# A change to a kernel

A Trainium2 kernel in Tile. Each change is traced through the code before it is run; then its result is given, and at the end why.

## The inputs

The reference program's inputs, by name, type and shape:

~~~text
L0_attn_x: float32 [1, 1024, 512]
L0_attn_Wq: float32 [4096, 512]
L0_attn_Wk: float32 [1024, 512]
L0_attn_Wv: float32 [1024, 512]
L0_attn_Wo: float32 [512, 4096]
L0_attn_q_norm_w: float32 [128]
L0_attn_k_norm_w: float32 [128]
L0_ffn_gate_w: int32 [512, 1792]
L0_ffn_gate_z: int32 [4, 1792]
L0_ffn_gate_s: float32 [4, 1792]
L0_ffn_up_w: int32 [512, 1792]
L0_ffn_up_z: int32 [4, 1792]
L0_ffn_up_s: float32 [4, 1792]
L0_ffn_down_w: int32 [1792, 512]
L0_ffn_down_z: int32 [14, 512]
L0_ffn_down_s: float32 [14, 512]
~~~

## The kernel

This version passes the check below.

~~~python
import math
from contextlib import ExitStack
import numpy as np
import concourse.bass as bass
import concourse.tile as tile
from concourse import mybir
from concourse.masks import make_identity
from concourse._compat import with_exitstack
F32 = mybir.dt.float32
F32R = mybir.dt.float32r
F16 = mybir.dt.float16
BF16 = mybir.dt.bfloat16
I32 = mybir.dt.int32
AF = mybir.ActivationFunctionType
ALU = mybir.AluOpType
AX = mybir.AxisListType
PSUM = bass.MemoryType.PSUM
DRAM = bass.MemoryType.DRAM
P = 128
S = 1024
DM = 512
H = 32
HKV = 8
NH = 4
HD = 128
FF = 1792
NI = FF // P
NT = S // P
HT = NT // 2
KT = DM // P
WARM = 40
QB = 256
NQT = QB // P
MAGIC = 0x5F3759DF
Q_SCALE = 2.0**11
P_SCALE = 2.0**14
V_SCALE = 2.0**14
X_SCALE = 2.0**4
W_SCALE = 2.0**14
FIRST_ORDER = ((3,), (2,), (1,), (0,))
ORDER = ((2,), (3,), (0,), (1,))
LAST_ORDER = ((2,), (3,), (1,), (0,))
AV_LAG = 9
KEYS_STEP = 4
VALUES_STEP = 24
LAST_ROOTS = {1: 24, 0: 36}
LAST_PAIRS = {4: 46, 5: 78, 6: 110, 7: 142, 2: 174, 3: 221, 0: 224, 1: 229}
LAST_QUERIES = {4: 217, 5: 219, 6: 225, 7: 227, 2: 233, 3: 235, 0: 241, 1: 243}
WO_SPLIT = 6
WO_SCALE = 8
WO_LOAD = 10
GATE_LOADS = [211, 219, 235, 251]
GATE_SUMS = [227, 235, 251, 259]
PF_BUFS = 5
P16_BUFS = 5
OH_BUFS = 8
_START = 2 ** (-(2 ** (-(math.log2(H) - 3))))
SLOPES = np.array([_START * _START**i for i in range(H)], dtype=np.float32)
STEEPER = [float(SLOPES[i]) / float(SLOPES[NH - 1]) for i in range(NH)]
@with_exitstack
def attention_gated_by_ffn_kernel(ctx, tc, x, gu_w, gu_z, gu_s, dn_w, dn_z, dn_s, wq, wkv, wo, qnw, knw, out):
    nc = tc.nc
    ve, se, ge, te, sp = nc.vector, nc.scalar, nc.gpsimd, nc.tensor, nc.sync
    const = ctx.enter_context(tc.tile_pool(name="const", bufs=1))
    dram = ctx.enter_context(tc.tile_pool(name="scratch", bufs=1, space=DRAM))
    psum = []
    def ps2(name):
        return psum[0].tile([P, 2, 512], F32, tag="s", name=name)
    def ps1(tag, name):
        return psum[0].tile([P, 512], F32, tag=tag, name=name)
    def rsqrt_seed(v, y):
        ve.tensor_scalar(y.bitcast(I32), v.bitcast(I32), 1, None, ALU.logical_shift_right)
        ve.tensor_scalar(y.bitcast(I32), y.bitcast(I32), -1, MAGIC, ALU.mult, ALU.add)
    def rsqrt(pool, v, y, name, meanwhile):
        t = pool.tile([P, v.shape[1]], F32, name=f"{name}_t")
        se.activation(y, v, AF.Sqrt)
        meanwhile()
        ve.reciprocal(y, y)
        ve.scalar_tensor_tensor(t, v, -0.5, y, ALU.mult, ALU.mult)
        ve.tensor_tensor(t, t, y, ALU.mult)
        ve.scalar_tensor_tensor(y, t, 1.5, y, ALU.add, ALU.mult)
    def split_r(src, hi, lo, meanwhile=lambda: None):
        se.copy(hi, src)
        meanwhile()
        ve.tensor_tensor(lo, src, hi.bitcast(F32) if hi.dtype == F32R else hi, ALU.subtract)
    def mm3(ps, lhs, rhs, first, last):
        (lh, ll), (rh, rl) = lhs, rhs
        te.matmul(ps, lhsT=lh, rhs=rh, start=first, stop=False)
        te.matmul(ps, lhsT=lh, rhs=rl, start=False, stop=False)
        te.matmul(ps, lhsT=ll, rhs=rh, start=False, stop=last)
    ident = const.tile([P, P], F32, name="ident")
    make_identity(nc, ident)
    ones_bf = const.tile([P, P], BF16, name="ones_bf")
    ve.memset(ones_bf, 1.0)
    rv = const.tile([P, HKV], F32, name="rv")
    swo = const.tile([P, HKV], F32, name="swo")
    swo16 = const.tile([P, HKV], BF16, name="swo16")
    sg = const.tile([P, HKV], F32, name="sg")
    isg = const.tile([P, HKV], F32, name="isg")
    rvs = const.tile([P, HKV], F32, name="rvs")
    wn = const.tile([P, HD], F32, name="wn")
    cs = const.tile([P, NH], F32, name="cs")
    rc = const.tile([P, 1], F32, name="rc")
    eps = const.tile([P, 3 * HKV // 2, NH], F32, name="eps")
    steep = const.tile([P, NH], F32, name="steep")
    for i in range(NH):
        ve.memset(steep[:, i : i + 1], (STEEPER[i] / Q_SCALE) ** 2)
    gsT = const.tile([P, NI, 2, KT], F32, name="gsT")
    kd = [dram.tile([P, 2, NT, 2 * HD], F16, name=f"kd{i}") for i in range(HKV // 2)]
    vd = [dram.tile([P, NT, 2 * HD], F16, name=f"vd{g}") for g in range(HKV)]
    qd = [dram.tile([NT, P, 2 * NH * HD], F16, name=f"qd{g}") for g in range(HKV)]
    ald = [dram.tile([1, 2 * HD], F32, name=f"ald{i}") for i in range(HKV // 2)]
    gd = dram.tile([NT, P, DM], F32, name="gd")
    left = ExitStack()
    xp = left.enter_context(tc.tile_pool(name="xnT", bufs=1))
    xth = xp.tile([P, KT, S], F16, name="xth")
    xtl = xp.tile([P, KT, S], F16, name="xtl")
    wp = left.enter_context(tc.tile_pool(name="w", bufs=1))
    wide = ctx.enter_context(tc.tile_pool(name="wide", bufs=2, side="right"))
    ffn = ExitStack()
    fp = ffn.enter_context(tc.tile_pool(name="ffn", bufs=1, side="right"))
    h = fp.tile([P, NI, S], F32, name="h")
    gp = ffn.enter_context(tc.tile_pool(name="gu", bufs=2, side="right"))
    fpsum = ffn.enter_context(tc.tile_pool(name="ffn_psum", bufs=4, space=PSUM))
    def pair(name):
        return fpsum.tile([P, 2, 512], F32, tag="pair", name=name)
    gu_raw, gu_int = {}, {}
    z16 = gp.tile([NI, KT * 256], F16, name="z16", bufs=1)
    pick = gp.tile([NI, NI, P], F16, name="pick", bufs=1)
    def gu_zeros():
        zt = gp.tile([NI, KT, 256], I32, tag="wi", name="zt", bufs=3)
        sp.dma_start(zt, gu_z.rearrange("k n c -> n k c"))
        se.copy(pick, ident[:NI, :NI].unsqueeze(2).to_broadcast([NI, NI, P]))
        se.copy(z16, zt.rearrange("n k c -> n (k c)"))
    def gu_load(it):
        wi = gp.tile([P, KT, 256], I32, tag="wi", name=f"gui{it}", bufs=3)
        if it:
            sp.dma_start(wi, gu_w[it])
        else:
            for m in range(2):
                sp.dma_start(wi[:, :, m * P : m * P + P], gu_w[it][:, :, m * P : m * P + P])
        gu_raw[it] = wi
    def gu_spread(it):
        ps = pair(f"z_ps{it}")
        for k in range(2):
            te.matmul(ps[:, k, :], lhsT=pick[:, it, :], rhs=z16[:, k * 512 : k * 512 + 512], start=True, stop=True)
        gu_raw[it, "z"] = ps.rearrange("p a c -> p (a c)").rearrange("p (k c) -> p k c", k=KT)
    def gu_subtract(it, m=None):
        if it not in gu_int:
            gu_int[it] = gp.tile([P, KT, 256], F16, tag="wq", name=f"guq{it}", bufs=3)
        c = slice(0, 256) if m is None else slice(m * P, m * P + P)
        ve.tensor_tensor(gu_int[it][:, :, c], gu_raw[it][:, :, c], gu_raw[it, "z"][:, :, c], ALU.subtract)
    gu_sums, behind = {}, ([], [])
    def gu_scaled(unit, m, j, ps):
        it, tb = unit
        w = ps.shape[1]
        if j == 0:
            if tb is None or m == 0:
                tag = m if tb is None else (it + tb + 1) % 2
                two = gu_sums[unit, "tile"] = gp.tile([P, 2, S], F32, tag=("gs", "us")[tag], name=f"g{m}_{it}_{tb}")
            else:
                two = gu_sums[unit, "tile"][:, :, 512:]
            for i in range(2):
                gu_sums[unit, m, 2 * i] = two[:, i, :w]
        a = gu_sums[unit, m, j - j % 2]
        scale = gsT[:, it, m, j : j + 1]
        if j % 2 == 0:
            se.activation(a, ps, AF.Copy, scale=scale)
        else:
            ve.scalar_tensor_tensor(a, ps, scale, a, ALU.mult, ALU.add)
    def gu_first(m, banks):
        two = gp.tile([P, 2, S], F32, tag=("gs", "us")[m], name=f"g{m}_first")
        parts = [two[:, 0, :512], two[:, 1, :512], two[:, 0, 512:]]
        for j, a in enumerate(parts):
            se.activation(a, banks[j], AF.Copy, scale=gsT[:, 0, m, j : j + 1])
        gu_sums[(0, 0), m, 0] = parts[0]
        def rest():
            a, b, c = parts
            ve.scalar_tensor_tensor(c, banks[3], gsT[:, 0, m, 3:4], c, ALU.mult, ALU.add)
            ge.tensor_tensor(a, a, b, ALU.add)
            ge.tensor_tensor(a, a, c, ALU.add)
        return rest
    def gu_total(unit, m):
        a = gu_sums[unit, m, 0]
        ge.tensor_tensor(a, a, gu_sums.pop((unit, m, 2)), ALU.add)
    def gu_gate(unit):
        a = gu_sums[unit, 0, 0]
        se.activation(a, a, AF.Silu)
    def gu_h(unit):
        it, tb = unit
        cols = slice(0, S) if tb is None else slice(tb * 512, tb * 512 + 512)
        engine = ge if tb is None and it % 2 else ve
        engine.tensor_tensor(h[:, it, cols], gu_sums.pop((unit, 0, 0)), gu_sums.pop((unit, 1, 0)), ALU.mult)
    def gu_finish(k):
        if behind[k]:
            (gu_gate, gu_h)[k](behind[k].pop(0))
    def gu_unit(it, tb, subtract=None, first=False, halfway=lambda: None, finish=True, meanwhile=lambda: None, total=True):
        unit = (it, tb)
        w = gu_int[it]
        rest = []
        if subtract is not None and tb is not None:
            gu_spread(subtract)
        for m in range(2):
            ws = slice(m * P, m * P + P)
            banks = {}
            for j in range(KT):
                if tb is None:
                    banks[j] = pair(f"gu_ps{it}_{m}_{j}")
                    for x in (xth, xtl):
                        for k in range(2):
                            te.matmul(
                                banks[j][:, k, :], lhsT=w[:, j, ws], rhs=x[:, j, k * 512 : k * 512 + 512], start=x is xth, stop=x is xtl
                            )
                    banks[j] = banks[j].rearrange("p a c -> p (a c)")
                else:
                    if j % 2 == 0:
                        both = pair(f"gu_ps{it}_{tb}_{m}_{j}")
                    banks[j] = both[:, j % 2, :]
                    if not (first and m == 0):
                        for x in (xth, xtl):
                            te.matmul(
                                banks[j], lhsT=w[:, j, ws], rhs=x[:, j, tb * 512 : tb * 512 + 512], start=x is xth, stop=x is xtl
                            )
                    elif j == KT - 1:
                        for c in (0, 256):
                            for x in (xth, xtl):
                                for i in range(KT):
                                    te.matmul(
                                        banks[i][:, c : c + 256], lhsT=w[:, i, ws], rhs=x[:, i, c : c + 256], start=x is xth, stop=x is xtl
                                    )
                if tb is None:
                    gu_scaled(unit, m, j, banks[j])
                elif j % 2 and not first:
                    for i in (j - 1, j):
                        gu_scaled(unit, m, i, banks[i])
                if j == 0 and finish and tb is None:
                    gu_finish(m)
                    if total and m == 1:
                        gu_total(unit, 0)
                if m == 0 and j == (1 if tb is not None else 0) and subtract is not None:
                    if tb is None:
                        gu_spread(subtract)
                    gu_subtract(subtract)
                    if subtract + 3 < NI:
                        gu_load(subtract + 3)
                if m == 0 and j == 1 and tb is None:
                    meanwhile()
            if first:
                rest.append(gu_first(m, banks))
            elif total and not (tb is None and m == 0):
                gu_total(unit, m)
            for _ in range(finish if tb is not None else 0):
                gu_finish(m)
            if m == 0:
                halfway()
        for k in range(2):
            behind[k].append(unit)
        return rest
    mv = [const.tile([P, HT, 2], F32, name=f"mv{i}") for i in range(2)]
    rstd, xs, xn, xt_ps, st = {}, {}, {}, {}, {}
    def ln_load(t):
        if t < HT:
            xs[t] = gp.tile([P, DM], F32, tag="dsi" if t % 2 else "dzi", name=f"xs{t}")
        else:
            k = t - HT
            xs[t] = h[:, NI - 2 + k // 2, (k % 2) * DM : (k % 2 + 1) * DM]
        sp.dma_start(xs[t], x[t * P : (t + 1) * P, :])
    def ln_stats(t):
        st[t] = const.tile([P, 6], F32, tag="st", name=f"st{t}", bufs=3)
        ve.bn_stats(st[t], xs[t])
    def ln_moments(t):
        ve.bn_aggr(mv[t // HT][:, t % HT, :], st.pop(t))
    def ln_rstd(half, meanwhile=lambda: None):
        var = const.tile([P, HT], F32, name=f"var{half}")
        ve.tensor_scalar(var, mv[half][:, :, 1], 1e-5, 1.0 / X_SCALE**2, ALU.add, ALU.mult)
        rstd[half] = const.tile([P, HT], F32, name=f"rstd{half}")
        rsqrt(const, var, rstd[half], f"ln{half}", meanwhile)
    def ln_norm(t):
        half, r = divmod(t, HT)
        xn[t] = gp.tile([P, DM], F32, tag="hl" if t % 2 else "hh", name=f"xn{t}", bufs=3)
        if t in (HT, HT + 1):
            if t == HT:
                shift = const.tile([P, HT], F32, name="shift")
                ve.scalar_tensor_tensor(shift, mv[half][:, :, 0], -1.0, rstd[half], ALU.mult, ALU.mult)
                xn["shift"] = shift
            se.activation(xn[t], xs[t], AF.Identity, bias=xn["shift"][:, r : r + 1], scale=rstd[half][:, r : r + 1])
            return
        ve.tensor_scalar(xn[t], xs[t], mv[half][:, r, 0:1], rstd[half][:, r : r + 1], ALU.subtract, ALU.mult)
    def ln_transpose(t):
        xt_ps[t] = pair(f"xt_ps{t}")[:, 0, :].rearrange("p (j c) -> p j c", j=KT)
        for j in range(KT):
            te.transpose(xt_ps[t][:, j, :], xn[t][:, j * P : j * P + P], ident)
    def ln_split(t):
        cols = slice(t * P, (t + 1) * P)
        split_r(xt_ps[t], xth[:, :, cols], xtl[:, :, cols])
    sp.dma_start(gsT, gu_s.rearrange("p n m k -> p (n m k)"))
    ve.tensor_scalar(gsT, gsT, 1.0 / X_SCALE, None, ALU.mult)
    for t in range(HT):
        ln_load(t)
        if t == 1:
            gu_zeros()
    gu_load(0)
    for t in range(HT, NT):
        ln_load(t)
    gu_load(1)
    gu_load(2)
    warm = pair("warm")[:, 0, :]
    for i in range(WARM):
        te.transpose(warm[:, :P], ident, ident)
    gu_spread(0)
    for t in range(HT):
        ln_stats(t)
        if t:
            ln_moments(t - 1)
    ln_moments(HT - 1)
    ln_rstd(0, lambda: gu_subtract(0, 0))
    for t in range(HT):
        ln_norm(t)
        ln_transpose(t)
    gu_subtract(0, 1)
    for t in range(HT):
        ln_split(t)
    for it in (1, 2):
        gu_spread(it)
        gu_subtract(it)
    for it in (3, 4, 5):
        gu_load(it)
    rest = gu_unit(0, 0, first=True, finish=False)
    for t in range(HT, NT):
        ln_stats(t)
        if t > HT:
            ln_moments(t - 1)
    ln_moments(NT - 1)
    ln_rstd(1)
    for t in range(HT, NT):
        ln_norm(t)
    for f in rest:
        f()
    gu_unit(1, 0, finish=False)
    for t in range(HT, NT):
        ln_transpose(t)
        ln_split(t)
    gu_unit(2, 0, finish=2)
    gu_unit(0, 1, finish=1)
    gu_unit(1, 1, finish=1)
    gu_unit(2, 1, 3, finish=1)
    dn_raw, dn_w_hl, dn_h_hl = {}, {}, {}
    def dn_load(it):
        if it % 2 == 0:
            wi = gp.tile([P, 2, DM], I32, tag="wi", name=f"dni{it}", bufs=3)
            sp.dma_start(wi, dn_w[it * P : (it + 2) * P, :].rearrange("(t p) c -> p t c", p=P))
            dn_raw["pair"] = (wi, wi.bitcast(F32))
        zi = gp.tile([P, DM], I32, tag="dzi", name=f"dnz{it}")
        si = gp.tile([P, DM], F32, tag="dsi", name=f"dns{it}")
        sp.dma_start(zi, dn_z[it].partition_broadcast(P))
        sp.dma_start(si, dn_s[it].partition_broadcast(P))
        dn_raw[it] = tuple(w[:, it % 2, :] for w in dn_raw["pair"]) + (zi, si)
    def dn_dequant(it, engine=ge):
        wi, wf, zi, si = dn_raw[it]
        ve.tensor_tensor(wf, wi, zi, ALU.subtract)
        engine.tensor_tensor(wf, wf, si, ALU.mult)
    def dn_split_w(it):
        if it % 2 == 0:
            wh = gp.tile([P, 2, DM], F32R, tag="wq", name=f"dnh{it}", bufs=3)
            wl = gp.tile([P, 2, DM], F32R, tag="dwl", name=f"dnl{it}")
            dn_w_hl["pair"] = (wh, wl)
        dn_w_hl[it] = tuple(w[:, it % 2, :] for w in dn_w_hl["pair"])
        split_r(dn_raw.pop(it)[1], *dn_w_hl[it])
    def dn_split_h(it, tb):
        hh = gp.tile([P, 512], F32R, tag="hh", name=f"hh{it}_{tb}", bufs=3)
        hl = gp.tile([P, 512], F32R, tag="hl", name=f"hl{it}_{tb}", bufs=3)
        split_r(h[:, it, tb * 512 : tb * 512 + 512], hh, hl)
        dn_h_hl[it, tb] = (hh, hl)
    wo_raw = {}
    def wo_squares_load(g):
        wo_raw[g] = gp.tile([P, NH, DM], F32, tag=("gs", "us")[g % 2], name=f"wo_sq{g}")
        sp.dma_start(wo_raw[g], wo[g * NH * HD : (g + 1) * NH * HD, :].rearrange("(i p) c -> p i c", p=P))
    def wo_squares(g):
        w = wo_raw.pop(g).rearrange("p i c -> p (i c)")
        se.activation(w, w, AF.Square, accum_out=swo[:, g : g + 1])
    qwb = wp.tile([P, HD], F32, name="qwb")
    kwb = wp.tile([P, HD], F32, name="kwb")
    wm = wp.tile([P, 1], F32, name="wm")
    def norm_weights():
        sp.dma_start(qwb, qnw.partition_broadcast(P))
        sp.dma_start(kwb, knw.partition_broadcast(P))
        ve.tensor_tensor(wn, qwb, kwb, ALU.mult)
        ve.tensor_reduce(wm, wn, AX.X, ALU.max, apply_absolute_value=True)
        ve.tensor_scalar(wm, wm, 1e-5, None, ALU.max)
        for i in range(NH):
            ve.tensor_scalar(cs[:, i : i + 1], wm, STEEPER[i] / (Q_SCALE * Q_SCALE * math.sqrt(HD)), None, ALU.mult)
        ve.reciprocal(rc, cs[:, NH - 1 : NH])
        ve.reciprocal(wm, wm)
        ve.tensor_scalar(wn, wn, wm, -Q_SCALE, ALU.mult, ALU.mult)
    clock, finishing = [0], {}
    def finish_step():
        for f in finishing.pop(clock[0], ()):
            f()
        clock[0] += 1
    def defer(steps, f):
        finishing.setdefault(clock[0] + steps, []).append(f)
    def spare(k, name):
        return (ps2 if k else pair)(name)[:, 0, :]
    class Projection:
        def __init__(self, k, kind, i):
            self.k, self.kind, self.i, self.name = k, kind, i, f"{kind}{i}"
            self.n = NH if kind == "q" else 2
            self.f, self.ss, self.inv = {}, {}, {}
            self.by_root = k < 3 * HKV // 2 - 2
        def load(self, j):
            if j == 0:
                self.raw = wide.tile([P, KT, 512], F32, tag="wide", name=f"w{self.name}")
            sp.dma_start(self.raw[:, j], (wq if self.kind == "q" else wkv)[self.i, :, j])
        def squares(self, i):
            if i == 0:
                self.sa = wp.tile([P, NH], F32, tag="sa", name=f"sa_{self.name}")
                self.sb = wp.tile([P, NH], BF16, tag="sb", name=f"sb_{self.name}")
                self.sq = wp.tile([P, KT, 256], BF16, tag="sq", name=f"sq_{self.name}")
            if i < self.n:
                se.activation(
                    self.sq[:, :, :HD], self.raw[:, :, i * HD : (i + 1) * HD], AF.Square, accum_out=self.sa[:, i : i + 1]
                )
                return
            se.copy(self.sb[:, : self.n], self.sa[:, : self.n])
            if self.kind == "kv":
                se.activation(self.sq, self.raw[:, :, 256:512], AF.Square)
        def norms(self):
            n = self.n
            pn = spare(self.k, f"n2_ps{self.k}")
            te.matmul(pn[:, 256 : 256 + n], lhsT=ones_bf, rhs=self.sb[:, :n], start=True, stop=True)
            if self.kind == "kv":
                for j in range(KT):
                    te.matmul(pn[:, :256], lhsT=ones_bf, rhs=self.sq[:, j, :], start=j == 0, stop=j == KT - 1)
            wo = pn[:, 384 : 384 + HKV]
            if self.k == len(projections) - 1:
                te.matmul(wo, lhsT=ones_bf, rhs=swo16, start=True, stop=True)
            self.am = wp.tile([P, NH], F32, tag="am", name=f"am_{self.name}", bufs=2)[:, :n]
            ve.tensor_scalar(self.am, pn[:, 256 : 256 + n], 1.0 / W_SCALE**2, 1e-30, ALU.mult, ALU.max)
            rsqrt_seed(self.am, self.am)
            self.eps = eps[:, self.k, :n]
            ve.scalar_tensor_tensor(self.eps, self.am, 1e-6 * X_SCALE**2, self.am, ALU.mult, ALU.mult)
            if self.kind == "q":
                ve.tensor_tensor(self.eps, self.eps, steep, ALU.mult)
            if self.k == len(projections) - 1:
                wo_factors(wo)
            if self.kind == "kv":
                self.al = wp.tile([P, 256], F32, tag="al", name=f"al{self.i}")
                ve.tensor_scalar(self.al, pn[:, :256], DM * (X_SCALE / V_SCALE) ** 2, 1e-30, ALU.mult, ALU.max)
                rsqrt_seed(self.al, self.al)
        def scale(self):
            if self.kind == "kv":
                sp.dma_start(ald[self.i], self.al[0:1, :])
                wv = self.raw[:, :, 256:512]
                ve.tensor_tensor(wv, wv, self.al.unsqueeze(1).to_broadcast([P, KT, 256]), ALU.mult)
        def factors(self):
            if self.kind == "kv":
                self.ri = wp.tile([P, 2], F32, tag="ri", name=f"ri{self.i}")
                sp.dma_start(self.ri, ald[self.i].rearrange("o (i p) -> p (o i)", p=P))
        def undo(self):
            if self.kind == "kv":
                ve.reciprocal(self.ri, self.ri)
                ve.tensor_scalar(rv[:, 2 * self.i : 2 * self.i + 2], self.ri, 1.0 / X_SCALE, None, ALU.mult)
        def split_head(self, i):
            if i == 0:
                self.wh = wp.tile([P, KT, 512], F16, tag="wh", name=f"wh_{self.name}", bufs=2)
                self.wl = wp.tile([P, KT, 512], F16, tag="wl", name=f"wl_{self.name}", bufs=2)
            c = slice(i * HD, (i + 1) * HD)
            se.activation(self.wh[:, :, c], self.raw[:, :, c], AF.Copy, scale=self.am[:, i : i + 1])
            self.behind(
                lambda: ve.scalar_tensor_tensor(
                    self.wl[:, :, c], self.raw[:, :, c], self.am[:, i : i + 1], self.wh[:, :, c], ALU.mult, ALU.subtract
                )
            )
        def behind(self, f):
            if self.k:
                defer(1, f)
            else:
                f()
        def split_values(self, i):
            s = (slice(None), slice(2 * i, 2 * i + 2), slice(256, 512))
            se.copy(self.wh[s], self.raw[s])
            self.behind(lambda: ve.tensor_tensor(self.wl[s], self.raw[s], self.wh[s], ALU.subtract))
        def tile(self, t):
            n, half, r = self.n, t // HT, t % HT
            if r == 0:
                self.f[half] = fq.tile([P, HT, n, HD], F32, tag="f", name=f"f_{self.name}_{half}", bufs=4)
                self.ss[half] = fq.tile([P, HT, n], F32, tag="ss", name=f"ss_{self.name}_{half}", bufs=3)
                self.jk = wp.tile([P, NH, HD], BF16, tag="jk", name=f"jk_{self.name}_{half}")
            ps = ps1("o" if t % 2 else "m", f"ps_{self.name}_{t}")
            rows = slice(t * P, (t + 1) * P)
            for j in range(KT):
                mm3(ps, (xth[:, j, rows], xtl[:, j, rows]), (self.wh[:, j, :], self.wl[:, j, :]), j == 0, j == KT - 1)
            se.copy(self.f[half][:, r], ps[:, : n * HD].rearrange("p (g d) -> p g d", g=n))
            for i in range(n):
                se.activation(
                    self.jk[:, i],
                    ps[:, i * HD : (i + 1) * HD],
                    AF.Square,
                    scale=STEEPER[i] / Q_SCALE if self.kind == "q" else 1.0,
                    accum_out=self.ss[half][:, r, i : i + 1],
                )
            if self.kind == "kv":
                if t == 0:
                    self.v16 = vp16.tile([P, 2, NT, 2, HD], F16, tag="v16", name=f"v16_{self.i}")
                v16 = self.v16[:, :, t]
                vp = ps[:, 256:512].rearrange("p (g d) -> p g d", g=2)
                se.copy(v16[:, :, 0, :], vp)
                defer(1, lambda: ve.tensor_tensor(v16[:, :, 1, :], vp, v16[:, :, 0, :], ALU.subtract))
                if t == NT - 1:
                    defer(3, self.store_values)
        def store_values(self):
            for i in range(2):
                sp.dma_start(vd[2 * self.i + i], self.v16[:, i].rearrange("p t a d -> p t (a d)"))
        def inverse(self, half):
            m = HT * self.n
            a = fq.tile([P, m], F32, tag="ms", name=f"ms_{self.name}_{half}")
            y = fq.tile([P, m], F32, tag="inv", name=f"inv_{self.name}_{half}")
            w = fq.tile([P, m], F32, tag="nwt", name=f"nwt_{self.name}_{half}")
            ve.scalar_tensor_tensor(
                a.rearrange("p (t g) -> p t g", t=HT),
                self.ss[half],
                1.0 / HD,
                self.eps.unsqueeze(1).to_broadcast([P, HT, self.n]),
                ALU.mult,
                ALU.add,
            )
            self.inv[half] = (y, a, w)
            if not self.by_root:
                rsqrt_seed(a, y)
        def root(self, half):
            y, a, w = self.inv[half]
            se.activation(y, a, AF.Sqrt)
        def newton(self, half, first):
            y, a, w = self.inv[half]
            if first and self.by_root:
                ve.reciprocal(y, y)
            ge.tensor_tensor(w, a, y, ALU.mult)
            ge.tensor_tensor(w, w, y, ALU.mult)
            ge.tensor_scalar(w, w, -0.5, 1.5, ALU.mult, ALU.add)
            ge.tensor_tensor(y, y, w, ALU.mult)
        def normalize(self, t):
            half, r, n = t // HT, t % HT, self.n
            f = self.f[half][:, r]
            ib = self.inv[half][0][:, n * r : n * r + n].unsqueeze(2).to_broadcast([P, n, HD])
            ge.tensor_tensor(f, f, ib, ALU.mult)
        def halves(self, t):
            f = self.f[t // HT][:, t % HT]
            n = self.n
            if self.kind == "q":
                a16 = fq.tile([P, 2, n, HD], F16, tag="a16", name=f"q16_{self.i}_{t}", bufs=5)
                hi, lo = a16[:, 0], a16[:, 1]
            else:
                a16 = fq.tile([P, 2, 2, HD], F16, tag="a16", name=f"k16_{self.i}_{t}", bufs=5)
                hi, lo = a16[:, :, 0, :], a16[:, :, 1, :]
                ve.tensor_tensor(f, f, wn.unsqueeze(1).to_broadcast([P, 2, HD]), ALU.mult)
            ve.tensor_copy(hi, f)
            ve.tensor_tensor(lo, f, hi, ALU.subtract)
            if self.k == len(projections) - 1:
                last_pairs[t] = a16
            else:
                defer(1, lambda: self.transposed(t, a16))
        def transposed(self, t, a16):
            tr = fq.tile([P, 2 * self.n, P], F16, tag="tr", name=f"tr_{self.name}_{t}", bufs=5)
            sp.dma_start_transpose(tr, a16.rearrange("p a g d -> p (a g d)"))
            defer(2, lambda: self.store(t, tr))
        def store(self, t, tr):
            if self.kind == "q":
                sp.dma_start(qd[self.i][t], tr.rearrange("p c t -> p (c t)"))
            else:
                sp.dma_start(kd[self.i][:, :, t, :], tr.rearrange("p (g a) t -> p g (a t)", g=2))
    projections = []
    for pr in range(HKV // 2):
        for kind, i in (("kv", pr), ("q", 2 * pr), ("q", 2 * pr + 1)):
            projections.append(Projection(len(projections), kind, i))
    def prepare(k, t):
        if k < len(projections):
            p = projections[k]
            if t == -1:
                for i in range(p.n + 1):
                    p.squares(i)
            elif t == 1:
                p.norms()
            elif t == 2:
                p.scale()
            elif t == 6:
                p.factors()
            if 2 <= t < 2 + p.n:
                p.split_head(t - 2)
            elif p.kind == "kv" and 4 <= t < 6:
                p.split_values(t - 4)
    def down_begin():
        dn_split_w(0)
        dn_split_h(0, 0)
        dn_dequant(1, ve)
    for it in range(3, NI):
        if it < 3 + 2 * KT:
            projections[(it - 3) // KT].load((it - 3) % KT)
        last = it == NI - 1
        gu_unit(
            it,
            None,
            it + 1 if not last else None,
            meanwhile={NI - 2: lambda: dn_dequant(0, ve), NI - 1: down_begin}.get(it, lambda: None),
            total=not last,
        )
        if it == NI - 5:
            prepare(0, -1)
        if it == NI - 4:
            prepare(0, 1)
        if it == NI - 3:
            dn_load(0)
            dn_load(1)
        if last:
            dn_load(2)
            dn_split_h(0, 1)
    acc = {}
    for it in range(NI):
        for tb in range(2):
            if it == 0:
                two = [pair(f"dn_ps{tb}_{i}") for i in range(2)]
                acc[tb] = [two[i // 2][:, i % 2, :] for i in range(4)]
            if tb == 0:
                if it + 2 < NI:
                    dn_dequant(it + 2)
                if it + 3 < NI:
                    dn_load(it + 3)
                if it + 1 < NI:
                    dn_split_w(it + 1)
            if it + 1 < NI:
                dn_split_h(it + 1, tb)
            wh, wl = dn_w_hl[it]
            hh, hl = dn_h_hl.pop((it, tb))
            for i in range(4):
                c = slice(i * P, i * P + P)
                mm3(acc[tb][i], (hh[:, c], hl[:, c]), (wh, wl), it == 0, it == NI - 1)
            if tb:
                if 0 <= it - 3 < HKV:
                    wo_squares_load(it - 3)
                if 0 <= it - 5 < HKV:
                    wo_squares(it - 5)
                if it in (1, 2):
                    gu_total((NI - 1, None), it - 1)
                elif it == 3:
                    gu_finish(0)
                elif it == 4:
                    gu_finish(1)
                elif it == 5:
                    norm_weights()
                elif NI - 6 <= it < NI - 1:
                    prepare(0, 8 - NI + it)
                if it == NI - 2:
                    prepare(1, -1)
            if it == NI - 1:
                for i in range(4):
                    go = h[:, i, tb * 512 : tb * 512 + 512]
                    se.activation(go, acc[tb][i], AF.Silu)
                    sp.dma_start(gd[tb * 4 + i], go)
    ffn.close()
    psum.append(ctx.enter_context(tc.tile_pool(name="psum", bufs=2, space=PSUM)))
    vp16 = left.enter_context(tc.tile_pool(name="values", bufs=1))
    fq = ctx.enter_context(tc.tile_pool(name="finish", bufs=2, side="right"))
    ap1 = ctx.enter_context(tc.tile_pool(name="attn1", bufs=2, side="right"))
    pt_pool = ctx.enter_context(tc.tile_pool(name="attn_pT", bufs=2, side="right"))
    def queue_half(p, half):
        last = p is projections[-1]
        def due(steps, i, f):
            if last and i is None:
                c = TILES + LAST_ROOTS[half]
            elif last:
                c = TILES + LAST_PAIRS[half * HT + i] - 4
            else:
                c = clock[0] + (i or 0)
            finishing.setdefault(c + steps, []).append(f)
        due(0, None, lambda: p.inverse(half))
        if p.by_root:
            due(1, None, lambda: p.root(half))
            due(2, None, lambda: p.newton(half, True))
        else:
            for i in range(3):
                due((i + 1) // 2, None, lambda i=i: p.newton(half, i == 0))
        later = int(p.by_root)
        for i in range(HT):
            t = half * HT + i
            due(4 + later, i, lambda t=t: p.halves(t))
            due(2 + later, i, lambda t=t: p.normalize(t))
    NB = S // QB
    blocks = [(g, qbs) for g in range(HKV) for qbs in (FIRST_ORDER if g == 0 else ORDER if g < HKV - 1 else LAST_ORDER)]
    units = [(g, qb, hh) for g, qbs in blocks for hh in range(NH) for qb in qbs]
    kT, vT, qT, woh, wol = {}, {}, {}, {}, {}
    trel, pT, oT, wor = {}, {}, {}, {}
    def load_keys(g):
        kT[g] = ap1.tile([P, NT, 2, P], F16, tag="kT", name=f"kT{g}")
        sp.dma_start(kT[g].rearrange("p t a k -> p t (a k)"), kd[g // 2][:, g % 2])
    def load_values(g):
        vT[g] = ap1.tile([P, NT, 2, HD], F16, tag="vT", name=f"vT{g}")
        sp.dma_start(vT[g].rearrange("p t a d -> p t (a d)"), vd[g])
    def load_queries(g, qb):
        qT[g, qb] = ap1.tile([P, NQT, 2, NH, P], F16, tag="qT", name=f"qT{g}_{qb}", bufs=2)
        sp.dma_start(
            qT[g, qb].rearrange("p t a g q -> p t (a g q)"), qd[g][qb * NQT : (qb + 1) * NQT].rearrange("t p c -> p t c")
        )
    last_pairs = {}
    def last_queries(t):
        g, qb = HKV - 1, t // NQT
        if (g, qb) not in qT:
            qT[g, qb] = ap1.tile([P, NQT, 2, NH, P], F16, tag="qT", name=f"qT{g}_{qb}", bufs=2)
        sp.dma_start_transpose(
            qT[g, qb][:, t % NQT].rearrange("p a g q -> p (a g) q"), last_pairs.pop(t).rearrange("p a g d -> p (a g d)")
        )
    def wo_squares_sums():
        ve.tensor_tensor(rvs, rv, rv, ALU.mult)
        ve.tensor_tensor(swo16, rvs, swo, ALU.mult)
    def wo_factors(sums):
        ve.tensor_scalar(sg, sums, 1.0 / W_SCALE**2, 1e-30, ALU.mult, ALU.max)
        rsqrt_seed(sg, sg)
        ve.reciprocal(isg, sg)
        ve.tensor_tensor(rvs, rv, sg, ALU.mult)
    def load_wo(g, i):
        wor[g, i] = late[0].tile([P, DM], F32, tag="wor", name=f"wor{g}_{i}", bufs=4)
        sp.dma_start(wor[g, i], wo[(g * NH + i) * HD : (g * NH + i + 1) * HD, :])
    def scale_wo(g, i):
        ge.tensor_scalar(wor[g, i], wor[g, i], rvs[:, g : g + 1], None, ALU.mult)
    def split_wo(g, i):
        woh[g, i] = late[0].tile([P, DM], F16, tag="woh", name=f"woh{g}_{i}", bufs=5)
        wol[g, i] = late[0].tile([P, DM], F16, tag="wol", name=f"wol{g}_{i}", bufs=5)
        raw = wor.pop((g, i))
        se.copy(woh[g, i], raw)
        ge.tensor_tensor(wol[g, i], raw, woh[g, i], ALU.subtract)
    def relative(g):
        rel = trel[g] = ap1.tile([P, S], F32, tag="trel", name=f"trel{g}")
        if g == 0:
            ge.iota(rel, pattern=[[-1, S]], base=S - P, channel_multiplier=1, allow_small_or_imprecise_dtypes=True)
            ge.affine_select(rel, rel, pattern=[[-1, S]], compare_op=ALU.is_ge, fill=1e20, base=S - P, channel_multiplier=1)
            ge.tensor_scalar(rel, rel, rc, float(SLOPES[NH - 1]), ALU.mult, ALU.mult)
        else:
            ge.tensor_scalar(rel, trel[g - 1], float(SLOPES[g * NH + NH - 1] / SLOPES[g * NH - 1]), None, ALU.mult)
    s_ps, pf, rows16, p16, av_ps, op_ps = {}, {}, {}, {}, {}, {}
    def scores(u, qt):
        g, qb, hh = units[u]
        w = (NQT * qb + qt + 1) * P
        ps = ps2(f"s{u}_{qt}").rearrange("p a c -> p (a c)")
        q = qT[g, qb][:, qt]
        for c0 in range(0, w, 512):
            c1 = min(w, c0 + 512)
            kt = kT[g][:, c0 // P : c1 // P]
            mm3(ps[:, c0:c1], (q[:, 0, hh, :], q[:, 1, hh, :]), (kt[:, :, 0, :], kt[:, :, 1, :]), True, True)
        s_ps[u, qt] = ps[:, :w]
    def biased(u, qt):
        ps = s_ps.pop((u, qt))
        w = ps.shape[1]
        if qt == 0:
            rows16[u] = [ap1.tile([P, NQT], F32, tag=f"row{k}", name=f"row{k}_{u}", bufs=4) for k in range(4)]
        least, total, inverse, scale = rows16[u]
        p = ap1.tile([P, S], F32, tag="pf", name=f"pf{u}_{qt}", bufs=PF_BUFS)[:, :w]
        c = slice(qt, qt + 1)
        g, qb, hh = units[u]
        ve.tensor_tensor_reduce(p, ps, trel[g][:, S - w :], cs[:, hh : hh + 1], 3e38, ALU.add, ALU.min, least[:, c])
        pf[u, qt] = p
    def exponentials(u, qt):
        p, c = pf[u, qt], slice(qt, qt + 1)
        least, total, inverse, scale = rows16[u]
        se.activation(p, p, AF.Exp, bias=least[:, c], scale=-1.0, accum_out=total[:, c])
        pf[u, qt] = p.rearrange("p (t k) -> p t k", k=P)
    def split_hi(u, qt):
        least, total, inverse, scale = rows16[u]
        if qt == 0:
            ve.reciprocal(inverse, total)
            se.activation(scale, inverse, AF.Copy, scale=P_SCALE)
        nk = pf[u, qt].shape[1]
        if units[u][1]:
            p16[u, qt] = ap1.tile([P, NT, 2, P], F16, tag="p16", name=f"p16_{u}_{qt}", bufs=P16_BUFS)[:, :nk]
        elif qt == 0:
            both = ap1.tile([P, NT, 2, P], F16, tag="p16", name=f"p16_{u}", bufs=P16_BUFS)
            both = both.rearrange("p t a k -> p (t a k)")[:, : 4 * NQT * P].rearrange("p (t a i k) -> p t a i k", t=2, a=2, i=NQT)
            ge.memset(both[:, 1, :, 0, :], 0.0)
            for i in range(NQT):
                p16[u, i] = both[:, : i + 1, :, i, :]
            p16[u] = both
        se.activation(p16[u, qt][:, :, 0, :], pf[u, qt], AF.Copy, scale=scale[:, qt : qt + 1])
    def split_lo(u, qt):
        p, h16 = pf.pop((u, qt)), p16.pop((u, qt))
        nk = p.shape[1]
        if qt == 0:
            pool, tag = (wide, "wide") if u % 4 < 2 else (pt_pool, "pT")
            pT[u] = pool.tile([P, NT, 2, QB], F16, tag=tag, name=f"pT{u}", bufs=2)
        hi, lo, scale = h16[:, :, 0, :], h16[:, :, 1, :], rows16[u][3][:, qt : qt + 1]
        ve.scalar_tensor_tensor(lo, p, scale, hi, ALU.mult, ALU.subtract)
        if u in p16:
            if qt == NQT - 1:
                sp.dma_start_transpose(
                    pT[u][:, :NQT].rearrange("p t a (i q) -> p (t a i) q", i=NQT),
                    p16.pop(u).rearrange("p t a i k -> p (t a i k)"),
                )
            return
        sp.dma_start_transpose(
            pT[u][:, :nk, :, qt * P : qt * P + P].rearrange("p t a q -> p (t a) q"), h16.rearrange("p t a k -> p (t a k)")
        )
    def values(u, part, between):
        g, qb, hh = units[u]
        nk = NQT * (qb + 1)
        if part == 0:
            av_ps[u] = ps1("o", f"av{u}")[:, :QB]
        ps = av_ps[u]
        per = nk // NQT
        for kt in range(part * per, part * per + per):
            if kt % per == per - 1:
                between()
            c0 = max(0, kt - NQT * qb) * P
            mm3(
                ps[:, c0:],
                (vT[g][:, kt, 0, :], vT[g][:, kt, 1, :]),
                (pT[u][:, kt, 0, c0:], pT[u][:, kt, 1, c0:]),
                kt == 0,
                kt == nk - 1,
            )
    def heads_hi(u):
        oh = late[0].tile([P, QB], F16, tag="oh", name=f"oh{u}", bufs=OH_BUFS)
        ol = late[0].tile([P, QB], F16, tag="ol", name=f"ol{u}", bufs=OH_BUFS)
        se.activation(oh, av_ps[u], AF.Copy, scale=1.0 / P_SCALE)
        oT[units[u]] = (oh, ol)
    def heads_lo(u):
        oh, ol = oT[units[u]]
        ve.scalar_tensor_tensor(ol, av_ps.pop(u), 1.0 / P_SCALE, oh, ALU.mult, ALU.subtract)
    final = blocks[-1][0], blocks[-1][1][0]
    def out_proj(g, qb, i, part):
        if part == 0:
            op_ps[g, qb, i] = last_ps[i] if (g, qb) == final else ps1("m", f"op{g}_{qb}_{i}")
        oh, ol = oT[g, qb, part]
        cols = slice(i * P, i * P + P)
        mm3(op_ps[g, qb, i], (oh[:, cols], ol[:, cols]), (woh[g, part], wol[g, part]), part == 0, part == NH - 1)
    gates = {}
    def gate_load(qb):
        gx = fq.tile([P, 2, NQT, DM], F32, tag="f", name=f"gx{qb}", bufs=4)
        t0 = qb * NQT
        sp.dma_start(gx[:, 0], gd[t0 : t0 + NQT].rearrange("t p c -> p t c"))
        sp.dma_start(gx[:, 1], x[t0 * P : (t0 + NQT) * P, :].rearrange("(t p) c -> p t c", p=P))
        gates[qb] = gx
    def gate_partial(qb, i):
        gx, yt = gates[qb], y_[0][:, qb * NQT + i, :]
        ge.tensor_tensor(yt, yt, gx[:, 0, i], ALU.mult)
        ge.tensor_tensor(yt, yt, gx[:, 1, i], ALU.add)
    def accumulate(g, qb, i, other=False):
        ps = op_ps.pop((g, qb, i))
        t = qb * NQT + i
        yt = y_[0][:, t, :]
        undo = isg[:, g : g + 1]
        if g == 0:
            ve.tensor_scalar(yt, ps, undo, None, ALU.mult)
        elif g < HKV - 1:
            ve.scalar_tensor_tensor(yt, ps, undo, yt, ALU.mult, ALU.add)
        else:
            gt = gates[qb][:, 0, i]
            ve.scalar_tensor_tensor(gt, ps, undo, gt, ALU.mult, ALU.mult)
            (ge if other else ve).tensor_tensor(gt, gt, yt, ALU.add)
            sp.dma_start(out[t * P : (t + 1) * P, :], gt)
    order = [(u, qt) for u in range(len(units)) for qt in range(NQT)]
    nn, BS = len(order), NH * NQT
    op_at, acc_at, q_at, op_first = {}, {}, {}, {}
    begin, free = 0, 0
    for k, (g, qbs) in enumerate(blocks[:-1]):
        steps = BS * len(qbs)
        for qb, lead in zip(blocks[k + 1][1], (6, 10) if steps > BS else (2, 5)):
            q_at.setdefault(begin + lead, []).append((blocks[k + 1][0], qb))
        begin += steps
        due = begin + AV_LAG + 1
        n, taken, done = max(free, due), 0, 0
        op_first.setdefault(g, n)
        for qb in qbs:
            for i in range(NQT):
                for part in range(NH):
                    op_at.setdefault(n, []).append((g, qb, i, part))
                    if part == NH - 1:
                        acc_at.setdefault(n + 1, []).append((g, qb, i))
                    taken, done = taken + 1, done + 1
                    if taken == 2 or n < due + done:
                        n, taken = n + 1, 0
        free = n + (taken > 0)
    late, y_ = [], []
    TILES = NT * len(projections)
    def at(n):
        return order[n] if 0 <= n < nn else None
    stages = {biased: 0, exponentials: 0, split_hi: 0, split_lo: 0}
    def advance(stage, n):
        while stages[stage] <= n and at(stages[stage]):
            stage(*at(stages[stage]))
            stages[stage] += 1
    def early_tile(c):
        if c % 2 == 0:
            scores(*at(c // 2))
        for stage, lag in ((biased, 1), (exponentials, 2), (split_hi, 5), (split_lo, 6)):
            if (c - lag) >= 0 and (c - lag) % 2 == 0:
                advance(stage, (c - lag) // 2)
    def step(n):
        nonlocal last_ps
        if n < nn:
            u, qt = order[n]
            g, qb, hh = units[u]
            for due in q_at.get(n, ()):
                if due[0] < HKV - 1:
                    load_queries(*due)
            for t, due in LAST_QUERIES.items():
                if due == n:
                    last_queries(t)
            if g + 1 < HKV:
                if n % (NB * BS) == KEYS_STEP:
                    relative(g + 1)
                    load_keys(g + 1)
                elif n % (NB * BS) == VALUES_STEP:
                    load_values(g + 1)
            scores(u, qt)
        done = at(n - AV_LAG - 1)
        done = done[0] if done and done[1] == NQT - 1 else None
        if done is not None:
            heads_hi(done)
        for stage, lag in ((biased, 1), (exponentials, 1), (split_hi, NQT + 1), (split_lo, NQT + 2)):
            advance(stage, n - lag)
        if done is not None:
            heads_lo(done)
        if n < nn + AV_LAG + 1:
            for due in acc_at.get(n, ()):
                accumulate(*due)
        finish_step()
        def project():
            for due in op_at.get(n, ()):
                out_proj(*due)
        if at(n - AV_LAG):
            values(*at(n - AV_LAG), project)
        else:
            project()
        if done is not None and units[done][:2] == final:
            g, qb, hh = units[done]
            if hh == 0:
                last_ps = [ps2(f"op_last{i}")[:, 0, :] for i in range(NQT)]
            for i in range(NQT):
                out_proj(g, qb, i, hh)
            if hh == NH - 1:
                for due in acc_at.get(nn + AV_LAG + 1, ()):
                    accumulate(*due, other=True)
                for i in range(NQT):
                    accumulate(g, qb, i)
        if n in GATE_LOADS:
            gate_load(LAST_ORDER[GATE_LOADS.index(n)][0])
        for i in range(NQT):
            if n - i in GATE_SUMS:
                gate_partial(LAST_ORDER[GATE_SUMS.index(n - i)][0], i)
        for lead, act in ((WO_SPLIT, split_wo), (WO_SCALE, scale_wo), (WO_LOAD, load_wo)):
            for g, first in op_first.items():
                if n + lead - first in range(0, 2 * NH, 2):
                    act(g, (n + lead - first) // 2)
    last_ps = None
    relative(0)
    for k, p in enumerate(projections):
        if k == len(projections) - 3:
            load_keys(0)
            load_values(0)
            for qb in blocks[0][1]:
                load_queries(0, qb)
        for t in range(NT):
            prepare(k + 1, t)
            if k + 2 < len(projections):
                if t < KT:
                    projections[k + 2].load(t)
                n = projections[k + 2].n
                for i in (range(n + 1)[: n // 2], range(n + 1)[n // 2 : n - n // 4], range(n + 1)[n - n // 4 :])[t - 5] if t >= 5 else ():
                    projections[k + 2].squares(i)
            if t == HT:
                p.undo()
            if (k, t) == (len(projections) - 3, HT + 1):
                wo_squares_sums()
            row = t if k < len(projections) - 1 else (t + HT) % NT
            p.tile(row)
            finish_step()
            if t % HT == HT - 1:
                queue_half(p, row // HT)
            c = (k - len(projections) + 2) * NT + t
            if c >= 0:
                for due in q_at.get(c // 2, ()) if c % 2 == 0 else ():
                    load_queries(*due)
                if c == 2 * KEYS_STEP:
                    relative(1)
                    load_keys(1)
                early_tile(c)
    left.close()
    late.append(ctx.enter_context(tc.tile_pool(name="attn2", bufs=2)))
    y_.append(late[0].tile([P, NT, DM], F32, name="y", bufs=1))
    for n in range(NT, nn + AV_LAG + 1):
        step(n)
def kernel(**inputs):
    import concourse.bacc as bacc
    from concourse.bass_utils import run_bass_kernel_spmd
    a = {n: np.asarray(v) for n, v in inputs.items()}
    gu = np.stack([a["L0_ffn_gate_w"].reshape(KT, P, NI, P), a["L0_ffn_up_w"].reshape(KT, P, NI, P)], axis=3)
    gs = np.stack([a["L0_ffn_gate_s"].reshape(KT, NI, P), a["L0_ffn_up_s"].reshape(KT, NI, P)], axis=2)
    wq = a["L0_attn_Wq"].T.reshape(KT, P, HKV, NH * HD)
    wk = a["L0_attn_Wk"].T.reshape(KT, P, HKV // 2, 2 * HD)
    wv = a["L0_attn_Wv"].T.reshape(KT, P, HKV // 2, 2 * HD)
    laid = {
        "x": a["L0_attn_x"].reshape(S, DM),
        "gu_w": gu.transpose(2, 1, 0, 3, 4).reshape(NI, P, KT, 2 * P),
        "gu_z": np.stack([a["L0_ffn_gate_z"].reshape(KT, NI, P), a["L0_ffn_up_z"].reshape(KT, NI, P)], axis=2).reshape(KT, NI, 2 * P),
        "gu_s": gs.transpose(3, 1, 2, 0),
        "dn_w": a["L0_ffn_down_w"],
        "dn_z": a["L0_ffn_down_z"],
        "dn_s": a["L0_ffn_down_s"],
        "wq": wq.transpose(2, 1, 0, 3),
        "wkv": np.concatenate([wk, wv], axis=3).transpose(2, 1, 0, 3),
        "wo": a["L0_attn_Wo"].T,
        "qnw": a["L0_attn_q_norm_w"],
        "knw": a["L0_attn_k_norm_w"],
    }
    nc = bacc.Bacc("TRN2", target_bir_lowering=False, num_devices=1)
    arrays, args = {}, []
    for name, v in laid.items():
        v = np.ascontiguousarray(v)
        arrays[f"in_{name}"] = v
        args.append(nc.dram_tensor(f"in_{name}", v.shape, mybir.dt.from_np(v.dtype), kind="ExternalInput").ap())
    args.append(nc.dram_tensor("out_y", (S, DM), F32, kind="ExternalOutput").ap())
    ET = mybir.EngineType
    with tile.TileContext(nc) as tc, tc.manual_schedule(engines={ET.PE, ET.DVE, ET.Activation, ET.Pool, ET.SP}):
        attention_gated_by_ffn_kernel(tc, *args)
    r = run_bass_kernel_spmd(nc, [arrays], core_ids=[0])
    return np.asarray(r.results[0]["out_y"]).reshape(1, S, DM)
~~~

## The check

Each version is built for the chip and then run in the instruction-level simulator with its race detector on. The run must end, and the outputs must be finite and agree with the reference within bounds. A version can fail by a data race, a semaphore race, a deadlock, NaN or inf, wrong values, a read of memory that it has not written, or a refusal by the build. The simulator fills memory that was never written with NaN and refuses most reads of bytes that still belong to an earlier tile. Tile gives a tile its slot at its first write; tiles of one tag take their slots in the order in which the code first writes them, while other ready work may be reordered; a deadlock over slots is found when the kernel is built.

## Change 1, to the kernel above

~~~diff
--- before.py
+++ after.py
@@ -44,7 +44,9 @@
 KEYS_STEP = 4
 VALUES_STEP = 24
 LAST_ROOTS = {1: 24, 0: 36}
-LAST_PAIRS = {4: 46, 5: 78, 6: 110, 7: 142, 2: 174, 3: 221, 0: 224, 1: 229}
+LAST_PAIRS = {4: 108, 5: 124, 6: 140, 7: 156, 2: 172, 3: 221, 0: 224, 1: 229}
+LATE_ROOTS = 32
+LATE_PAIRS = [44, 60, 76, 92]
 LAST_QUERIES = {4: 217, 5: 219, 6: 225, 7: 227, 2: 233, 3: 235, 0: 241, 1: 243}
 WO_SPLIT = 6
 WO_SCALE = 8
@@ -663,22 +665,25 @@
     pt_pool = ctx.enter_context(tc.tile_pool(name="attn_pT", bufs=2, side="right"))
     def queue_half(p, half):
         last = p is projections[-1]
+        late = p is projections[-2] and half == 1
         def due(steps, i, f):
-            if last and i is None:
+            if late:
+                c = TILES + (LATE_ROOTS if i is None else LATE_PAIRS[i] - 4)
+            elif last and i is None:
                 c = TILES + LAST_ROOTS[half]
             elif last:
                 c = TILES + LAST_PAIRS[half * HT + i] - 4
             else:
                 c = clock[0] + (i or 0)
             finishing.setdefault(c + steps, []).append(f)
-        due(0, None, lambda: p.inverse(half))
+        due(int(p.by_root), None, lambda: p.inverse(half))
         if p.by_root:
-            due(1, None, lambda: p.root(half))
-            due(2, None, lambda: p.newton(half, True))
+            due(2, None, lambda: p.root(half))
+            due(4, None, lambda: p.newton(half, True))
         else:
             for i in range(3):
                 due((i + 1) // 2, None, lambda i=i: p.newton(half, i == 0))
-        later = int(p.by_root)
+        later = 3 * p.by_root
         for i in range(HT):
             t = half * HT + i
             due(4 + later, i, lambda t=t: p.halves(t))
@@ -777,6 +782,11 @@
                 p16[u, i] = both[:, : i + 1, :, i, :]
             p16[u] = both
         se.activation(p16[u, qt][:, :, 0, :], pf[u, qt], AF.Copy, scale=scale[:, qt : qt + 1])
+    def transpose_pairs(dst, pairs):
+        if clock[0] < TILES:
+            defer(1, lambda: sp.dma_start_transpose(dst, pairs))
+        else:
+            sp.dma_start_transpose(dst, pairs)
     def split_lo(u, qt):
         p, h16 = pf.pop((u, qt)), p16.pop((u, qt))
         nk = p.shape[1]
@@ -787,12 +797,12 @@
         ve.scalar_tensor_tensor(lo, p, scale, hi, ALU.mult, ALU.subtract)
         if u in p16:
             if qt == NQT - 1:
-                sp.dma_start_transpose(
+                transpose_pairs(
                     pT[u][:, :NQT].rearrange("p t a (i q) -> p (t a i) q", i=NQT),
                     p16.pop(u).rearrange("p t a i k -> p (t a i k)"),
                 )
             return
-        sp.dma_start_transpose(
+        transpose_pairs(
             pT[u][:, :nk, :, qt * P : qt * P + P].rearrange("p t a q -> p (t a) q"), h16.rearrange("p t a k -> p (t a k)")
         )
     def values(u, part, between):
@@ -950,11 +960,6 @@
     last_ps = None
     relative(0)
     for k, p in enumerate(projections):
-        if k == len(projections) - 3:
-            load_keys(0)
-            load_values(0)
-            for qb in blocks[0][1]:
-                load_queries(0, qb)
         for t in range(NT):
             prepare(k + 1, t)
             if k + 2 < len(projections):
@@ -965,6 +970,12 @@
                     projections[k + 2].squares(i)
             if t == HT:
                 p.undo()
+                if k == len(projections) - 3:
+                    load_keys(0)
+                    for qb in blocks[0][1]:
+                        load_queries(0, qb)
+                elif k == len(projections) - 2:
+                    load_values(0)
             if (k, t) == (len(projections) - 3, HT + 1):
                 wo_squares_sums()
             row = t if k < len(projections) - 1 else (t + HT) % NT
~~~

### Trace

1. Hunks in order.
 - Constants: `LAST_PAIRS` re-times rows 4 to 7 and 2 of the last projection; new `LATE_ROOTS = 32` and `LATE_PAIRS = [44, 60, 76, 92]`.
 - `queue_half`: half 1 of `projections[-2]` becomes `late` and is queued by the new constants. For `by_root` projections, inverse, root, newton, normalize and halves move later. Tags touched: `f`, `ss`, `ms`, `inv`, `nwt`, `a16`, `tr`.
 - `transpose_pairs`: before clock `TILES`, the transposes of `p16` into `pT` are deferred one clock.
 - Loads: `load_keys(0)`, the first `load_queries` and `load_values(0)` move later (tags `kT`, `qT`, `vT`).

2. Clock. `TILES = NT * len(projections)` = 8*12 = 96. `finish_step` runs once per tile and once per `step(n)`, with n starting at 8, so the clock at step n is 96 + n - 8. `LAST_ROOTS`, `LATE_ROOTS` and the pair lists are all added to `TILES` in these units. Below, T+m means clock 96+m.

3. `by_root` shift. With k < 10: inverse at +1, root +2, newton +4, normalize `2 + later` = +5+i, halves +7+i. Normalize follows newton. Does a tag of `fq` overflow? Halves come every 4 clocks. `inv` has 2 slots: the first half's `y` is last read by normalize at +8, while the half after next is queued at +8 and first writes its `y` in root at +10. `ms` and `nwt` end with newton at +4. For `f` (4 slots), the last halves of a half runs at +10, and the fifth half's first copy comes at about +12. `ss` (3 slots) is read at +1. This closes.

4. Handover to k = 10. k = 9 half 1 is queued at clock 80: inverse 81, root 82, newton 84, normalize 85 to 88. k = 10 half 0 is queued at 84, with `later = 0`: inverse 84, newtons 84, 85, 85, normalize 86 to 89. k = 9 half 0, queued at 76, has normalize 81 to 84. Does k = 10 half 0 seed its `inv` before that last normalize at 84? Inside clock 84, the list for k = 9 half 0 was appended at 76 and so precedes the closure appended at 84. The slot's last reader is issued first, and this closes.

5. The late half. `late = p is projections[-2] and half == 1` gives k = 10, which is query group 6, rows 4 to 7. `by_root` is `k < 10`, hence False. Its inverse is at T+32 and its newtons at T+32, T+33, T+33. Normalize of row i is at `LATE_PAIRS[i] - 4 + 2`: T+42, T+58, T+74, T+90. Halves are at T+44, T+60, T+76, T+92.

6. The last projection, k = 11, also not `by_root`. Half 1: inverse at T+24, normalize at T+106, T+122, T+138, T+154. Half 0: inverse at T+36, normalize at T+222, T+227, T+170, T+219. Three halves now hold their factors across overlapping ranges.

7. Do the slots of these three suffice?
 - `f`, 4 slots: late, last half 1 and last half 0 are three. `gate_load` first asks at step 211, T+203, when late and half 1 are finished. Closes.
 - `ss`, 3 slots: the order is k10 half 0, k10 half 1, k11 half 1, k11 half 0. The fourth takes the slot of k10 half 0, already read at clock 84. Closes.
 - `ms` and `nwt`, 2 slots each: half 1 is finished with both after its newtons at T+25, before T+36. Closes.
 - `inv`: `y = fq.tile([P, m], F32, tag="inv", ...)` names no `bufs`, and `fq` is opened with `bufs=2`. Its last reader is `normalize`, through `ib = self.inv[half][0][:, ...]`, on Pool.

8. `inv` by hand. At T+24, `rsqrt_seed(a, y)` first writes half 1's `y`: slot one, live through T+154. At T+32, late's `y` takes slot two, live through T+90. At T+36, `inverse(0)` of k = 11 runs `rsqrt_seed(a, y)` and first writes a third `y`. The two slots are held until T+90 at the earliest.

9. Can the wait at T+36 be met? The Vector write of the third `y` waits for `ge.tensor_tensor(f, f, ib, ALU.mult)` of late row 3 at T+90, or of half 1's row 7 at T+154. Those are Pool instructions placed after `newton(0, ...)` of k = 11 half 0 at T+36 and T+37, whose `ge.tensor_tensor(w, a, y, ALU.mult)` reads the third `y`. Pool therefore stops at this newton, waiting for Vector, and Vector waits for Pool's later normalize. The builder is entered with `tc.manual_schedule(engines={ET.PE, ET.DVE, ET.Activation, ET.Pool, ET.SP})`, so both engines keep the written order; the Trainium skill says VectorE and GpSimdE queues are strict FIFO. The cycle is closed.

10. Would the order of slot reuse change this? Reuse of either slot needs a normalize later than T+36 on Pool. Before the change, k10 half 1's `y` was finished around clock 93, so only the two halves of k = 11 coexisted and two slots sufficed. That agrees with the passing constants.

11. `transpose_pairs`. The last deferral is `split_lo` at c = 14, clock 95, which runs at clock 96 in step 8; `values(0, 0)` starts at step 9. The lambda holds its operands. At c = 15 no `split_lo` runs, since (15-6) is odd. No transpose is lost.

12. Moved loads. `load_keys(0)` and `load_queries` at k = 9, t = 4 precede `scores` at k = 10, t = 0. The data for kv0 and q0 were stored many tiles earlier. `load_values(0)` at k = 10, t = 4 precedes step 9. Late rows go to `qd[6][4..7]`, stored by about T+95; group 6 starts at step 192, and its queries load shortly before the blocks that read them. These close.

13. Weighing. Steps 3, 4, 11 and 12 close. Steps 8 and 9 give a circular wait over the two `inv` slots, independent of timing, met while slots are assigned and before any value is computed. The forecast is a deadlock found when the kernel is built: the third `inv` tile at T+36 waits for a normalize that lies behind its own newton on Pool.

Verdict before the run: it deadlocks (chance of passing: 4 in 100).

### Result

The version deadlocked.

~~~text
DeadlockException: Deadlock detected!
Tile inv_q7_0_6223 (needed by I-6226, InstTensorScalarPtr from kernel.py::74) is waiting for a slot of tag 'inv' of pool 'finish' (bufs=2); all of that tag's slots are held by inv_q6_1_6074, inv_q7_1_5836.
Tile s23_0_6296 (needed by I-6297, InstMatmult from kernel.py::90) is waiting for a slot of tag 's' of pool 'psum' (bufs=2); all of that tag's slots are held by s22_0_6207, s22_1_6251.
If the tiles on a line above must be live at the same time, raise bufs= for their tag or give some of them another tag.
  line 1030, in kernel: with tile.TileContext(nc) as tc, tc.manual_schedule(engines={ET.PE, ET.DVE, ET.Activation, ET.Pool, ET.SP}):
~~~

## Trying a fix

Step 8 of the trace found this fault, and step 9 closed the cycle. `inv_q7_0` is the third `y`; the holders `inv_q6_1` and `inv_q7_1` fill `bufs=2`. The `s23_0` line, step 46 or T+38, is likely only its consequence. A third `inv` slot keeps the new timings.

~~~diff
--- before.py
+++ after.py
@@ -517,5 +517,5 @@
             m = HT * self.n
             a = fq.tile([P, m], F32, tag="ms", name=f"ms_{self.name}_{half}")
-            y = fq.tile([P, m], F32, tag="inv", name=f"inv_{self.name}_{half}")
+            y = fq.tile([P, m], F32, tag="inv", name=f"inv_{self.name}_{half}", bufs=3)
             w = fq.tile([P, m], F32, tag="nwt", name=f"nwt_{self.name}_{half}")
             ve.scalar_tensor_tensor(
~~~

With three slots, all three factor tiles coexist from T+36, and no later `inv` tile is asked for. The slot adds 16 fp32, 64 bytes per partition; the counted projection-phase total is near 209,800 of about 212,992. Five `a16` slots cover rows 4 to 7 and 2, held until T+209. `f`, `ss`, `ms` and `nwt` also fit. The remaining risk is a race or deadlock that this fault hid. Chance of passing: 90 in 100.

The patched version passed the check.

The run confirms that a third `inv` slot is enough and that no further fault stood behind the first one in the check; the patched version was not run on a chip. The patch cures the fault. It keeps every timing of the change and adds no order, and gives up only 64 bytes per partition. The counts for `f`, `ss`, `ms`, `nwt` and `a16` stay as they were, and no other place needs mending.

## Why change 1 failed

The rule comes from the message and the code: a slot is freed only after its tile's last access, so under a manual schedule the last access to at least one of the tag's slots must not stand behind work that needs the waiting tile. Before the change, `normalize` of half 1 of `projections[-2]` ended before the last projection's first `inverse`. Of these three `y` tiles, only the two of the last projection overlapped, and two slots sufficed.

On a chip. The build stops while the instructions are being ordered, so no program exists and nothing reaches a chip.

The trace in hindsight. Steps 8 and 9 decided it, and both hold: the third `inv` tile at `TILES + 36`, and Pool's newton ahead of the normalize that would free a slot.

Step 4 holds too: the last normalize of k = 9 half 0 was appended at 76, so at clock 84 it is issued before the seed of k = 10 half 0, which was appended at 84.

To carry over. When a change moves the first write or the last access of a pooled tile, list for each tag the first write and last access of every tile on the new clock, and compare the most that are live at once with `bufs`, following the default where no `bufs` is given. Where more are live than there are slots, the new tile's first write must wait. That is a deadlock only if the last accesses that would free a slot themselves stand behind that write or behind work that needs it.
